# A change to a kernel

A Trainium2 kernel in raw Bass. Each change is traced through the code before it is run; then its result is given, and at the end why.

## The inputs

From the reference program:

~~~python
kernel_name = 'mk_adj_ffn_d1_adj_256_5df999'
_drawn_inputs = setup_inputs
def setup_inputs(seed: int = 0):
    np.random.seed(seed)
    _w = jnp.asarray
    def _rec_inputs():
        import jax
        import jax.numpy as jnp
        _gk = jax.random.key(seed)
        x = -0.000929 + 1 * jax.random.normal(jax.random.fold_in(_gk, 1), (8192, 256), jnp.float32)
        _a = jax.random.bernoulli(jax.random.fold_in(_gk, 2), 0.00195312, (8192, 8192))
        _a = jnp.logical_or(_a, jnp.swapaxes(_a, -1, -2))
        _a = jnp.logical_or(_a, jnp.eye(8192, dtype=bool))
        adj = _a.astype(jnp.int32)
        return x, adj
    x, adj = _rec_inputs()
    def _L0_gnn_setup():
        import jax, jax.numpy as jnp
        import numpy as np
        N = 4096
        IN_F = 256
        OUT_F = 64
        HEADS = 4
        NEG_SLOPE = 0.2
        key = jax.random.key(seed)
        k1, k2, k3, k4 = jax.random.split(key, 4)
        x = jax.random.normal(k1, (N, IN_F), dtype=jnp.float32)
        W = jax.random.normal(k2, (HEADS, IN_F, OUT_F), dtype=jnp.float32) * (1.0 / np.sqrt(IN_F))
        a = jax.random.normal(k3, (HEADS, 2 * OUT_F), dtype=jnp.float32) * (1.0 / np.sqrt(2 * OUT_F))
        adj_matrix = jax.random.randint(k4, (N, N), 0, 2, dtype=jnp.int32)
        return {'x': x, 'W': W, 'a': a, 'adj_matrix': adj_matrix}
    _L0_gnn_all = _L0_gnn_setup()
    _L0_gnn_in = {k: v for k, v in _L0_gnn_all.items() if k in ('W', 'a', )}
    del _L0_gnn_all
    def _L0_ffn_setup():
        import jax, jax.numpy as jnp
        import numpy as np
        E = 8
        K = 2
        D = 256
        H = 512
        DOUT = 256
        EPS = 1e-05
        key = jax.random.key(seed)
        ks = jax.random.split(key, 9)
        s = 0.02
        return {'x': jax.random.normal(ks[0], (4, 8192, D), jnp.float32), 'gamma': 1.0 + 0.05 * jax.random.normal(ks[1], (D,), jnp.float32), 'beta': 0.05 * jax.random.normal(ks[2], (D,), jnp.float32), 'Wr': 0.01 * jax.random.normal(ks[3], (D, E), jnp.float32), 'br': jnp.zeros((E,), jnp.float32), 'W1': s * jax.random.normal(ks[4], (E, D, H), jnp.float32), 'b1': s * jax.random.normal(ks[5], (E, H), jnp.float32), 'W2': s * jax.random.normal(ks[6], (E, H, DOUT), jnp.float32), 'b2': s * jax.random.normal(ks[7], (E, DOUT), jnp.float32)}
    _L0_ffn_all = _L0_ffn_setup()
    _L0_ffn_in = {k: v for k, v in _L0_ffn_all.items() if k in ('gamma', 'beta', 'Wr', 'br', 'W1', 'b1', 'W2', 'b2', )}
    del _L0_ffn_all
    return {
        "x": x,
        "adj": adj,
        "L0_gnn_W": _L0_gnn_in["W"],
        "L0_gnn_a": _L0_gnn_in["a"],
        "L0_ffn_gamma": _L0_ffn_in["gamma"],
        "L0_ffn_beta": _L0_ffn_in["beta"],
        "L0_ffn_Wr": _L0_ffn_in["Wr"],
        "L0_ffn_br": _L0_ffn_in["br"],
        "L0_ffn_W1": _L0_ffn_in["W1"],
        "L0_ffn_b1": _L0_ffn_in["b1"],
        "L0_ffn_W2": _L0_ffn_in["W2"],
        "L0_ffn_b2": _L0_ffn_in["b2"],
    }
def setup_inputs(seed=0):
    import zlib
    import numpy as np
    out = dict(_drawn_inputs(seed))
    spreads = {'L0_ffn_br': (0.0, 0.1)}
    factors = {'L0_ffn_gamma': 5.943, 'L0_ffn_beta': 5.066, 'L0_ffn_b1': 8.0, 'L0_ffn_b2': 4.321}
    for name, (base, spread) in spreads.items():
        noise = np.random.default_rng([zlib.crc32(name.encode()), seed]).standard_normal(out[name].shape)
        drawn = base * np.exp(spread * noise) if base else spread * noise
        out[name] = jnp.asarray(drawn.astype(out[name].dtype))
    for name, factor in factors.items():
        out[name] = (out[name] * factor).astype(out[name].dtype)
    return out
~~~

## The kernel

This version passes the check below. Parts that the changes do not touch are left out, as marked.

~~~python
from contextlib import ExitStack
import concourse.bass as bass
from concourse import mybir
F32 = mybir.dt.float32
F32R = mybir.dt.float32r
BF16 = mybir.dt.bfloat16
F16 = mybir.dt.float16
F8 = mybir.dt.float8e4
F8W = mybir.dt.float8e5
U32 = mybir.dt.uint32
ALU = mybir.AluOpType
ACT = mybir.ActivationFunctionType
AX = mybir.AxisListType.X
RMAX = bass.bass_isa.ReduceOp.max
P = 128
SLOPE = 0.2
LN_EPS = 1e-5
SHARP = 2.0 ** 80
TIE = 2.0 ** 20
HALF_TOP = 2.0 ** 14
TILES = 4
CH = TILES * P
# ... lines 23 to 26 left out
    rows = s_dram.rearrange("(u h) n -> u h n", u=1)[:, :, c * CH:(c + 1) * CH].broadcast_to([P, H, CH])
# ... lines 28 to 30 left out
    rows = adj8.rearrange("(c i) (l j) -> c l i j", i=CH, j=CH // 2)
# ... lines 32 to 36 left out
def cast_rows(pool, adj, adj8, casts, k):
# ... lines 38 to 42 left out
    pool.dma_start(to[c, m // (CASTS // 2), p0:p0 + P // (CASTS // 2)],
                   adj.rearrange("(k p q) j -> k p q j", q=2, p=P // (CASTS // 2))[k]).then_inc(casts[c % 2], 16)
def make_identity(nc, pool, ident, written):
    nc.gpsimd.memset(ident[:, :], 0.0).then_inc(written, 1)
    pool.wait_ge(written, 1)
    nc.gpsimd.affine_select(out=ident[:, :], in_=ident[:, :], compare_op=ALU.not_equal, fill=1.0,
                            base=0, pattern=[[-1, P]], channel_multiplier=1).then_inc(written, 1)
def past(c, n):
    return not isinstance(c, int) or c >= n
def turns(eng, chunks, ring, step):
    for slot in range(ring):
        step(0, slot)
# ... lines 55 to 61 stand in the diff
    RING = 4
    HO, G = H * O, 2 * H
    HALF = TILES // 2
    cE, cF, dsharp, ndst = (keep[name] for name in ("cE", "cF", "dsharp", "ndst"))
    with ExitStack() as ctx:
        def sb(name, shape, dt=F32):
            return ctx.enter_context(nc.sbuf_tensor(name, shape, dt))
        def ps(name, shape, dt=F32):
            return ctx.enter_context(nc.psum_tensor(name, shape, dt))
        def sem(name):
            return ctx.enter_context(nc.semaphore(name))
        ident = sb("p_ident", [P, P])
        ones = sb("p_ones", [P, P])
# ... lines 75 to 100 left out
        score = [sb(f"p_score{k}", [G, CH]) for k in range(2)]
        blank = sb("p_blank", [P, TILES, slots.shape[1]])
        psX = [ps(f"p_psX{k}", [P, KD, CH]) for k in range(2)]
        psS = [ps(f"p_psS{k}", [G, CH]) for k in range(2)]
# ... lines 105 to 109 left out
        s_const = sem("p_const")
# ... lines 111 to 128 left out
        s_sps = sem("p_scores_in_psum")
        s_score = sem("p_scores_ready")
# ... lines 131 to 135 left out
        s_exp = sem("p_factor_exps")
# ... lines 137 to 174 left out
        def _(sp):
# ... lines 176 to 182 left out
            def store(c):
                sp.wait_ge(s_score, c + 1)
                sp.dma_start(s_dram[:, c * CH:(c + 1) * CH], score[c % 2][0:H, :]).then_inc(s_sst[c % 2], 16)
# ... lines 186 to 191 left out
                    store(c - RING - 2)
# ... lines 193 to 199 stand in the diff
                load_src(sp, s_dram, ahead, c, H)
            sp.wait_ge(casts[0], 16 * CASTS)
            for Q in range(len(ahead["raw"])):
                load_raw(sp, adj8, ahead, Q)
            sp.wait_ge(filled, 16)
        @block.vector
        def _(dve):
            tt = nc.vector.tensor_tensor
            def fold():
                dve.wait_ge(s_w, 16 * KD)
                whole = "p k n -> p (k n)"
                tt(wsq[:, :, :].rearrange(whole), wext[:, :, :].rearrange(whole), wext[:, :, :].rearrange(whole),
                   ALU.mult).then_inc(s_sq, 1)
# ... lines 213 to 328 left out
            def root(c):
                act.wait_ge(s_aggr, c + 1)
                if c >= 2:
                    act.wait_ge(s_rstd, c - 1)
                act.sem_inc(s_carry, 1)
                nc.scalar.activation(std[c % 2][:, :], meanvar[c % 2][:, :, 1], ACT.Sqrt,
                                     bias=eps[:, 0:1]).then_inc(s_std, 1)
# ... lines 336 to 345 left out
            def turned(c):
                act.wait_ge(s_xps, c + 1)
                nc.scalar.activation(xnT(c), psX[c % 2][:, :, :], ACT.Copy).then_inc(s_xT, 1)
            def scored(c):
                act.wait_ge(s_sps, c + 1)
                if c >= 2:
                    act.wait_ge(s_sst[c % 2], 16 * (c // 2))
                    act.wait_ge(s_dps, c - 1)
                act.sem_inc(s_carry, 1)
                nc.scalar.activation(score[c % 2][:, :], psS[c % 2][:, :], ACT.Copy).then_inc(s_score, 1)
# ... lines 356 to 390 left out
        def _(pe):
            def turn(c):
                k = c % 2
                pe.wait_ge(s_xnD, c + 1)
                pe.wait_ge(s_xnA, c + 1)
                if c >= 2:
                    pe.wait_ge(s_xT, c - 1)
                pe.sem_inc(s_carry, 1)
                for t in range(TILES):
                    for kd in range(KD):
                        last = nc.tensor.transpose(psX[k][:, kd, t * P:(t + 1) * P],
                                                   xn[k][:, t, kd * P:(kd + 1) * P], ident[:, :])
                last.then_inc(s_xps, 1)
            def scores(c):
                pe.wait_ge(s_xT, c + 1)
                if c == 0:
                    pe.wait_ge(s_fold, 3 * KD)
                if c >= 2:
                    pe.wait_ge(s_score, c - 1)
                pe.sem_inc(s_carry, 1)
                for kd in range(KD):
                    last = nc.tensor.matmul(psS[c % 2][:, :], wsd[:, kd, :], xnT(c)[:, kd, :],
                                            start=(kd == 0), stop=(kd == KD - 1))
                last.then_inc(s_sps, 1)
# ... lines 415 to 435 left out
            for c in range(NC):
                turn(c)
                if c:
                    scores(c - 1)
                if c >= 2:
                    flip(c - 2)
            scores(NC - 1)
            flip(NC - 2)
# ... lines 444 to 450 stand in the diff
    COLS = QT * P
    QUADS = N // COLS
    TOTAL = NC * QUADS
    O1 = O + 1
    WIDE = 2 * O1
    TH = TILES * H
# ... lines 457 to 463 stand in the diff
    cE, cF, dsharp, ndst = (keep[name] for name in ("cE", "cF", "dsharp", "ndst"))
    with ExitStack() as ctx:
        def sb(name, shape, dt=F32):
            return ctx.enter_context(nc.sbuf_tensor(name, shape, dt))
        def sem(name):
            return ctx.enter_context(nc.semaphore(name))
# ... lines 470 to 493 left out
        s_post = sem("g_post_steps")
# ... lines 495 to 501 stand in the diff
        def by_act(Q):
# ... lines 503 to 525 left out
        def _(sp):
            def turn(Q):
                c = Q // QUADS
                if Q % QUADS == 0:
                    sp.wait_ge(casts[c % 2], 16 * CASTS * (c // 2 + 1))
                if Q >= RAWS:
                    A_ready(sp, Q - RAWS)
                load_raw(sp, adj8, ahead, Q)
            part = N // COPIES
            blanks = 1
            for Q in range(TOTAL):
                c, q = Q // QUADS, Q % QUADS
                if Q + RAWS < TOTAL:
                    turn(Q + RAWS)
# ... lines 540 to 553 stand in the diff
                pool.wait_ge(s_post, STEPS * (c + 1))
                pool.wait_ge(s_copied, 16 * COPIES)
                pool.dma_start(x1_v[c], packed.rearrange("p (b q d) -> p b q d", b=2, q=2),
                               accum_op=ALU.add).then_inc(s_out, 16)
# ... lines 558 to 699 left out
        def _(pe):
            def products(c, turn, q):
                for bank in range(NB):
# ... lines 703 to 712 left out
                    for jj in range(QT):
                        for h, lo, hi in ((LAST, 0, O1), (0, 0, WIDE), (LAST, O1, WIDE), (1, 0, WIDE), (2, 0, WIDE)):
                            rows = V[:, QT * q + jj, term, h, :, :].rearrange("p a o -> p (a o)")
                            at = WIDE * h
                            last = nc.tensor.matmul(acc[:, bank, at:at + hi - lo], mask[:, h, jj, t * P:(t + 1) * P],
                                                    rows[:, lo:hi], start=(q == 0 and jj == 0 and h == LAST and lo == 0),
                                                    stop=(q == QUADS - 1 and jj == QT - 1 and h == 2),
                                                    skip_group_check=True)
                    if q == QUADS - 1 and bank < NB - 1:
                        last.then_inc(s_bank, 1)
                last.then_inc(s_used, 1)
# ... lines 724 to 737 stand in the diff
            return ctx.enter_context(nc.sbuf_tensor(name, shape, dt))
        def sem(name):
            return ctx.enter_context(nc.semaphore(name))
        ident = sb("r_ident", [P, P])
# ... lines 742 to 748 stand in the diff
        meanvar = [sb(f"r_meanvar{k}", [P, TILES, 2]) for k in range(RING)]
        std = [sb(f"r_std{k}", [P, TILES]) for k in range(RING)]
# ... lines 751 to 789 stand in the diff
        s_gb = sem("r_gamma_beta_loaded")
        s_small = sem("r_small_loaded")
# ... lines 792 to 797 left out
        s_rstd = sem("r_rstd_ready")
# ... lines 799 to 832 stand in the diff
            make_identity(nc, pool, ident, s_id)
            nc.gpsimd.memset(eps2[:, :], LN_EPS * LN_EPS).then_inc(s_const, 1)
# ... lines 835 to 863 stand in the diff
            def root(c):
                k = c % RING
                act.wait_ge(s_aggr, c + 1)
                nc.scalar.activation(std[k][:, :], meanvar[k][:, :, 1], ACT.Sqrt, bias=eps2[:, 0:1],
                                     scale=1.0 + LN_EPS).then_inc(s_std, 1)
            def turned(c):
                k = c % 2
                act.wait_ge(s_xps, c + 1)
# ... lines 872 to 891 stand in the diff
            def measure(c):
# ... lines 893 to 902 left out
            def normalise(c):
                k = c % RING
                dve.wait_ge(s_std, c + 1)
                nc.vector.reciprocal(rstd[k][:, :], std[k][:, :]).then_inc(s_rstd, 1)
                dve.wait_ge(s_rstd, c + 1)
                for t in range(TILES):
# ... lines 909 to 978 stand in the diff
                k = c % 2
                pe.wait_ge(s_nrm, c + 1)
                if c >= 2:
                    pe.wait_ge(s_xT, c - 1)
                for t in range(TILES):
                    for kd in range(KD):
# ... lines 985 to 1019 stand in the diff
        def sb(name, shape, dt=F32):
            return ctx.enter_context(nc.sbuf_tensor(name, shape, dt))
        def sem(name):
            return ctx.enter_context(nc.semaphore(name))
# ... lines 1024 to 1030 stand in the diff
        w1l = [sb(f"e_w1l{k}", [P, KD, HID], F32R) for k in range(2)]
# ... lines 1032 to 1035 left out
        rows = [sb(f"e_rows{k}", [P, TILES, W]) for k in range(RING)]
        xT = [sb(f"e_xT{k}", [P, KD, CH]) for k in range(2)]
# ... lines 1038 to 1048 left out
        s_own = sem("e_table_loaded")
        s_colps = sem("e_cols_in_psum")
        s_cols = sem("e_cols_ready")
        s_rows = [sem(f"e_rows_loaded{k}") for k in range(RING)]
# ... lines 1053 to 1072 left out
        slots_v = slots.rearrange("(c t p) f -> c p t f", p=P, t=TILES)
        block = ctx.enter_context(nc.Block())
        @block.sync
        def _(sp):
# ... lines 1077 to 1088 stand in the diff
                if t:
                    sp.wait_ge(s_w1l, t)
                sp.dma_start(w1raw.rearrange("p (k n) -> p k n", k=KD),
                             w1[bass.ds(e, 1), :, :].rearrange("u (k p) n -> p (u k) n", p=P)).then_inc(s_w1, 16)
                if t:
                    sp.wait_ge(s_w2l, t)
                sp.dma_start(w2raw.rearrange("p (k n) -> p k n", k=M),
                             w2[bass.ds(e, 1), :, :].rearrange("u (k p) n -> p (u k) n", p=P)).then_inc(s_w2, 16)
# ... lines 1097 to 1134 left out
            def turned(t):
                k = t % 2
                act.wait_ge(s_xps, t + 1)
                if t >= 2:
                    act.wait_ge(s_xl, t - 1)
                for kd in range(KD):
                    last = copy(xT[k][:, kd, :], psX[:, kd, :], ACT.Identity, bias=cols[:, KD + kd:KD + kd + 1],
                                scale=cols[:, kd:kd + 1])
                last.then_inc(s_xT, 1)
# ... lines 1144 to 1224 left out
        def _(pe):
            def turn(t):
                pe.wait_ge(s_rows[t % RING], 16 * (t // RING) + 16)
                if t:
                    pe.wait_ge(s_xT, t)
                for j in range(TILES):
                    for kd in range(KD):
                        last = nc.tensor.transpose(psX[:, kd, j * P:(j + 1) * P],
                                                   rows[t % RING][:, j, kd * P:(kd + 1) * P], ident[:, :])
                last.then_inc(s_xps, 1)
# ... lines 1235 to 1269 left out
            for n in range(M * NS):
# ... lines 1271 to 1274 left out
                second(n)
def layer(nc, x, adj, gnn_w, gnn_a, gamma, beta, wr, br, w1, b1, w2, b2, out):
    N, D = x.shape
    H, _, O = gnn_w.shape
    NE = w1.shape[0]
    NT = N // P
# ... lines 1281 to 1288 stand in the diff
        casts = [graph.enter_context(nc.semaphore(f"adj_rows_cast{k}")) for k in range(2)]
        filled = graph.enter_context(nc.semaphore("slots_blanked"))
        V_flat = sb("V", [P, NT * 2 * H * 2 * (O + 1)], F16)
        V = V_flat[:, :].rearrange("p (n f h a o) -> p n f h a o", n=NT, f=2, h=H, a=2)
        keep = {name: sb(name, [P, NT, H]) for name in ("cE", "cF", "dsharp")}
        keep["ndst"] = sb("ndst", [P, NT])
        keep["V_flat"] = V_flat
        ahead = {"raw": [sb(f"raw{k}", [P, 2, CH, 2], F8W) for k in range(3)],
# ... lines 1297 to 1306 stand in the diff
    import numpy as _np
# ... lines 1308 to 1320 left out
~~~

## The check

Each version is built for the chip and then run in the instruction-level simulator with its race detector on. The run must end, and the outputs must be finite and agree with the reference within bounds. A version can fail by a data race, a semaphore race, a deadlock, NaN or inf, wrong values, a read of memory that it has not written, or a refusal by the build. The simulator fills memory that was never written with NaN and refuses most reads of bytes that still belong to an earlier tile.

## Change 1, to the kernel above

~~~diff
--- before.py
+++ after.py
@@ -55,7 +55,7 @@
     with eng.Fori(1, chunks // ring) as i:
         for slot in range(ring):
             step(i, slot)
-def project(nc, x, adj, adj8, casts, gnn_w, gnn_a, s_dram, slots, filled, V, keep, ahead):
+def project(nc, x, adj, adj8, casts, gnn_w, gnn_a, s_dram, slots, filled, spare, V, keep, ahead):
     N, D = x.shape
     H, _, O = gnn_w.shape
     NT, NC, KD = N // P, N // CH, D // P
@@ -193,7 +193,7 @@
             for c in range(NC - RING - 2, NC):
                 store(c)
             sp.wait_ge(s_blank, 2)
-            sp.dma_start(slots[0:CH, :].rearrange("(t p) f -> p t f", p=P), blank[:, :, :]).then_inc(filled, 16)
+            sp.dma_start(slots[spare:spare + CH, :].rearrange("(t p) f -> p t f", p=P), blank[:, :, :]).then_inc(filled, 16)
             for k in range(2):
                 sp.wait_ge(s_sst[k], 16 * (NC // 2))
             for c in range(2):
@@ -444,7 +444,7 @@
             flip(NC - 1)
             for c in range(NC):
                 products(c)
-def attend(nc, x, adj, adj8, casts, filled, s_dram, x1_dram, slots, V, keep, ahead, H, O):
+def attend(nc, x, adj, adj8, casts, filled, s_dram, x1_dram, slots, spare, V, keep, ahead, H, O):
     N = adj.shape[0]
     NT, NC = N // P, N // CH
     QT = 4
@@ -457,7 +457,7 @@
     NG = 2 * TH
     NB = 2 * TILES
     LAST = H - 1
-    SLOT_TILES = slots.shape[0] // CH
+    BLANKS = (slots.shape[0] - spare) // CH
     RAWS, SETS, PAIR = 3, 3, 2
     DENS = 5
     STEPS = 3
@@ -495,7 +495,7 @@
         s_out = sem("g_x1_added")
         s_carry = sem("g_wait_carrier")
         x1_v = token_rows(x1_dram[0:N, :])
-        slots_v = slots.rearrange("(c a r) f -> c a (r f)", a=16, r=CH // 16)
+        slots_v = slots[spare:, :].rearrange("(c a r) f -> c a (r f)", a=16, r=CH // 16)
         sums_v = sums[:, :, :].rearrange("p (n t h) o -> p h n t o", h=H, n=2)
         packed = bass.AP(sums[:, 0, 0:1].tensor, sums[:, 0, 0:1].offset,
                          [list(sums[:, 0, 0:1].ap[0]), [1, TH * O]])
@@ -540,14 +540,14 @@
                 if Q % 2 == 1 and Q // 2 < COPIES:
                     at = slice(Q // 2 * part, (Q // 2 + 1) * part)
                     sp.dma_start(x1_dram[at, :], x[at, :]).then_inc(s_copied, 16)
-                if Q % 6 == 5 and blanks < SLOT_TILES:
+                if Q % 6 == 5 and blanks < BLANKS:
                     sp.dma_start(slots_v[blanks], slots_v[0]).then_inc(filled, 16)
                     blanks += 1
                 if q == QUADS - 1 and c + 2 < NC:
                     sp.wait_ge(s_step, QUADS * (c + 1))
                     sp.wait_ge(s_cmp, QUADS * (c + 1))
                     load_src(sp, s_dram, ahead, c + 2, H)
-            sp.wait_ge(filled, 16 * SLOT_TILES)
+            sp.wait_ge(filled, 16 * BLANKS)
         @block.gpsimd
         def _(pool):
             def add(c):
@@ -724,14 +724,17 @@
             for c in range(NC):
                 for q in range(QUADS):
                     products(c, c, q)
-def route(nc, x1_dram, slots, table, gamma, beta, wr, br, N):
+def route(nc, x1_dram, slots, table, gamma, beta, wr, br, N, NS):
     D = x1_dram.shape[1]
     NE = wr.shape[1]
     NT, NC, KD = N // P, N // CH, D // P
-    SLOT_TILES = slots.shape[0] // CH
-    STEPS_E = N // CH
+    REGION = N // CH + 1
     W = slots.shape[1]
     RING = 4
+    GROUP = 2
+    GT = GROUP * TILES
+    NG = NC // GROUP
+    SEATS = 2 * NE
     BIG = 1e30
     with ExitStack() as ctx:
         def sb(name, shape, dt=F32):
@@ -742,7 +745,7 @@
         gb = sb("r_gamma_beta", [2 * KD, P])
         cols = sb("r_cols", [P, 2 * KD])
         wrs = sb("r_wr", [P, KD, NE])
-        brow = sb("r_br", [P, NE])
+        bcol = sb("r_br", [NE, 1])
         eps2 = sb("r_eps2", [P, 1])
         xs = [sb(f"r_xs{k}", [P, TILES, D]) for k in range(RING)]
         stats = [sb(f"r_stats{k}", [P, TILES, 6]) for k in range(RING)]
@@ -751,39 +754,40 @@
         rstd = [sb(f"r_rstd{k}", [P, TILES]) for k in range(RING)]
         rows = sb("r_rows", [P, NT, W])
         xT = [sb(f"r_xT{k}", [P, KD, CH]) for k in range(2)]
-        logits = sb("r_logits", [P, NT, NE])
-        rest = sb("r_rest", [P, NT, NE])
-        tmp = sb("r_tmp", [P, NT, NE])
-        first = sb("r_first", [P, NT, NE])
-        second = sb("r_second", [P, NT, NE])
-        both = sb("r_both", [P, NT, NE])
-        best = sb("r_best", [P, 2, NT])
-        rank = sb("r_rank", [P, 2, NT])
-        gap = sb("r_gap", [P, NT])
-        onep = sb("r_onep", [P, NT])
-        wtop = sb("r_wtop", [P, 2, NT])
+        score = [sb(f"r_score{k}", [NE, CH]) for k in range(2)]
+        tmp = sb("r_tmp", [P, GT, NE])
+        first = [sb(f"r_first{k}", [P, GT, NE]) for k in range(2)]
+        rest = sb("r_rest", [P, GT, NE])
+        second = [sb(f"r_second{k}", [P, GT, NE]) for k in range(2)]
+        both = [sb(f"r_both{k}", [P, GT, NE], BF16) for k in range(2)]
+        best = sb("r_best", [P, 2, GT])
+        rank = sb("r_rank", [P, 2, GT])
+        gap = [sb(f"r_gap{k}", [P, GT]) for k in range(3)]
         rev = sb("r_rev", [P, NE])
-        carry = sb("r_carry", [P, NE, NT])
-        upto = sb("r_upto", [P, NE, NT])
-        place = sb("r_place", [P, NT, NE])
-        tri = sb("r_tri", [P, P])
-        ones = sb("r_ones", [P, P])
-        levels = sb("r_levels", [P, STEPS_E])
-        over = sb("r_over", [P, NE, STEPS_E])
+        tri = sb("r_tri", [P, P], BF16)
+        ones = sb("r_ones", [P, P], BF16)
+        start0 = sb("r_region_starts", [P, NE])
+        place = [sb(f"r_place{k}", [P, GT + 1, NE]) for k in range(2)]
+        slot = sb("r_slot", [P, 2, NT], U32)
         count = sb("r_count", [P, NE])
-        ends = sb("r_ends", [P, NE])
-        base = sb("r_base", [P, NE])
-        tiles = sb("r_tiles", [P, SLOT_TILES])
-        past_end = sb("r_past_end", [P, SLOT_TILES, NE])
-        owner = sb("r_owner", [P, SLOT_TILES])
-        owner_i = sb("r_owner_i", [P, SLOT_TILES], U32)
-        totals = sb("r_totals", [P, NE, NT])
-        slot_f = sb("r_slot_f", [P, 2, NT])
-        slot = sb("r_slot", [P, 2, NT], U32)
+        levels = sb("r_levels", [P, REGION - 1])
+        over = sb("r_over", [P, NE, REGION - 1])
+        sizes = sb("r_sizes", [P, SEATS])
+        homes = sb("r_homes", [P, SEATS + 1])
+        ends = sb("r_ends", [P, SEATS])
+        moves = sb("r_moves", [P, SEATS])
+        hops = sb("r_hops", [P, SEATS])
+        unit = sb("r_unit", [P, SEATS])
+        tiles = sb("r_tiles", [P, NS])
+        past_end = sb("r_past_end", [P, NS, SEATS])
+        picked = sb("r_picked", [P, NS, SEATS])
+        found = sb("r_found", [P, 2, NS])
+        table_i = sb("r_table", [P, 2, NS], U32)
+        fill_i = sb("r_fill", [P, NE], U32)
         psX = [ctx.enter_context(nc.psum_tensor(f"r_psX{k}", [P, KD, CH], F32)) for k in range(2)]
+        psS = ctx.enter_context(nc.psum_tensor("r_psS", [NE, CH], F32))
         psL = ctx.enter_context(nc.psum_tensor("r_psL", [P, NT, NE], F32))
-        psW = ctx.enter_context(nc.psum_tensor("r_psW", [P, NT, NE], F32))
-        psT = ctx.enter_context(nc.psum_tensor("r_psT", [P, NT, NE], F32))
+        psW = ctx.enter_context(nc.psum_tensor("r_psW", [P, GT + 1, NE], F32))
         psC = ctx.enter_context(nc.psum_tensor("r_psC", [P, 2 * KD], F32))
         s_id = sem("r_identity")
         s_const = sem("r_const")
@@ -799,34 +803,48 @@
         s_nrm = sem("r_rows_ready")
         s_xps = sem("r_xT_in_psum")
         s_xT = sem("r_xT_ready")
+        s_sps = sem("r_scores_in_psum")
+        s_score = sem("r_scores_ready")
         s_lg = sem("r_logits_in_psum")
         s_v = sem("r_vector_steps")
         s_gap = sem("r_gap_ready")
-        s_exp = sem("r_exp_ready")
         s_both = sem("r_picks_ready")
         s_pos = sem("r_positions_in_psum")
+        s_placed = sem("r_places_ready")
         s_slot = sem("r_slots_ready")
-        s_gate = sem("r_gate_written")
-        s_owner = sem("r_owner_ready")
+        s_gate1 = sem("r_first_gates")
+        s_gate2 = sem("r_second_gates")
+        s_table = sem("r_table_ready")
+        s_fill = sem("r_fill_starts_ready")
+        s_filled = sem("r_tails_blanked")
         s_tab = sem("r_table_stored")
         s_sc1 = sem("r_first_scattered")
         s_sc2 = sem("r_second_scattered")
         s_carry = sem("r_wait_carrier")
         x1_v = x1_dram[0:N, :].rearrange("(c t p) d -> c p t d", p=P, t=TILES)
+        blank = slots[NE * REGION * CH:(NE * REGION + 1) * CH, :].rearrange("(a r) f -> a (r f)", a=16)
         block = ctx.enter_context(nc.Block())
+        def of(g):
+            return slice(GT * g, GT * (g + 1))
         @block.sync
         def _(sp):
             sp.dma_start(xs[0][:, :, :], x1_v[0]).then_inc(s_x[0], 16)
             sp.dma_start(gb[0:KD, :], gamma.rearrange("(k p) -> k p", p=P)).then_inc(s_gb, 16)
             sp.dma_start(gb[KD:2 * KD, :], beta.rearrange("(k p) -> k p", p=P)).then_inc(s_gb, 16)
             sp.dma_start(wrs[:, :, :], wr.rearrange("(k p) e -> p k e", p=P)).then_inc(s_small, 16)
-            sp.dma_start(brow[:, :], br.rearrange("(u e) -> u e", u=1).broadcast_to([P, NE])).then_inc(s_small, 16)
+            sp.dma_start(bcol[:, :], br.rearrange("(e u) -> e u", u=1)).then_inc(s_small, 16)
             for c in range(1, NC):
                 if c >= RING:
                     sp.wait_ge(s_nrm, c - RING + 1)
                 sp.dma_start(xs[c % RING][:, :, :], x1_v[c]).then_inc(s_x[c % RING], 16)
-            sp.wait_ge(s_owner, 1)
-            sp.dma_start(table, owner_i[0:1, :]).then_inc(s_tab, 16)
+            sp.wait_ge(s_fill, 1)
+            for e in range(NE):
+                at = sp.value_load(fill_i[0:1, e:e + 1], min_val=0, max_val=NE * REGION * CH - CH)
+                sp.dma_start(slots[bass.ds(at, CH), :].rearrange("(a r) f -> a (r f)", a=16),
+                             blank).then_inc(s_filled, 16)
+            sp.wait_ge(s_table, 2)
+            sp.dma_start(table, table_i[0:1, :, :].rearrange("p a n -> p (a n)")).then_inc(s_tab, 16)
+            sp.wait_ge(s_filled, 16 * NE)
             sp.wait_ge(s_tab, 16)
         @block.gpsimd
         def _(pool):
@@ -835,29 +853,42 @@
             nc.gpsimd.memset(ones[:, :], 1.0).then_inc(s_const, 1)
             nc.gpsimd.iota(rev[:, :], pattern=[[-1, NE]], base=NE, channel_multiplier=0,
                            allow_small_or_imprecise_dtypes=True).then_inc(s_const, 1)
-            nc.gpsimd.iota(levels[:, :], pattern=[[CH, STEPS_E]], base=0, channel_multiplier=0,
+            nc.gpsimd.iota(start0[:, :], pattern=[[REGION * CH, NE]], base=0, channel_multiplier=0,
                            allow_small_or_imprecise_dtypes=True).then_inc(s_const, 1)
-            nc.gpsimd.iota(tiles[:, :], pattern=[[1, SLOT_TILES]], base=0, channel_multiplier=0,
+            nc.gpsimd.iota(levels[:, :], pattern=[[CH, REGION - 1]], base=CH, channel_multiplier=0,
                            allow_small_or_imprecise_dtypes=True).then_inc(s_const, 1)
-            nc.gpsimd.memset(carry[:, :, :], 1.0).then_inc(s_const, 1)
-            pool.wait_ge(s_const, 6)
-            nc.gpsimd.memset(carry[:, :, 0:1], 0.0).then_inc(s_const, 1)
+            nc.gpsimd.iota(tiles[:, :], pattern=[[1, NS]], base=0, channel_multiplier=0,
+                           allow_small_or_imprecise_dtypes=True).then_inc(s_const, 1)
+            nc.gpsimd.iota(homes[:, 0:SEATS], pattern=[[0, 2], [REGION, NE]], base=0, channel_multiplier=0,
+                           allow_small_or_imprecise_dtypes=True).then_inc(s_const, 1)
+            nc.gpsimd.memset(homes[:, SEATS:SEATS + 1], float(NE * REGION)).then_inc(s_const, 1)
+            nc.gpsimd.memset(sizes[:, :], 1.0).then_inc(s_const, 1)
+            nc.gpsimd.memset(unit[:, :], 1.0).then_inc(s_const, 1)
+            nc.gpsimd.memset(hops[:, :], 1.0).then_inc(s_const, 1)
+            nc.gpsimd.iota(rows[:, :, D].bitcast(U32), pattern=[[P, NT]], base=0,
+                           channel_multiplier=1).then_inc(s_const, 1)
+            pool.wait_ge(s_const, 12)
+            nc.gpsimd.memset(hops[:, NE - 1:NE], float(1 - NE)).then_inc(s_const, 1)
             nc.gpsimd.affine_select(out=tri[:, :], in_=ones[:, :], compare_op=ALU.is_gt, fill=0.0, base=0,
                                     pattern=[[1, P]], channel_multiplier=-1).then_inc(s_const, 1)
-            nc.gpsimd.iota(rows[:, :, D].bitcast(U32), pattern=[[P, NT]], base=0,
-                           channel_multiplier=1).then_inc(s_const, 1)
-            pool.wait_ge(s_const, 9)
-            pool.wait_ge(s_nrm, NC)
-            pool.wait_ge(s_slot, 1)
-            pool.wait_ge(s_gate, 1)
-            for t in range(NT):
-                nc.gpsimd.indirect_dma_start(out=slots, out_offset=bass.IndirectOffsetOnAxis(slot[:, 0, t:t + 1], 0),
-                                             in_=rows[:, t, :], in_offset=None).then_inc(s_sc1, 16)
-            pool.wait_ge(s_slot, 2)
-            pool.wait_ge(s_gate, 2)
-            for t in range(NT):
-                nc.gpsimd.indirect_dma_start(out=slots, out_offset=bass.IndirectOffsetOnAxis(slot[:, 1, t:t + 1], 0),
-                                             in_=rows[:, t, :], in_offset=None).then_inc(s_sc2, 16)
+            pool.wait_ge(s_const, 14)
+            def scatter(g, k, landed):
+                for t in range(GT * g, GT * (g + 1)):
+                    nc.gpsimd.indirect_dma_start(out=slots,
+                                                 out_offset=bass.IndirectOffsetOnAxis(slot[:, k, t:t + 1], 0),
+                                                 in_=rows[:, t, :], in_offset=None).then_inc(landed, 16)
+            for g in range(NG):
+                pool.wait_ge(s_nrm, GROUP * (g + 1))
+                pool.wait_ge(s_slot, 2 * g + 1)
+                pool.wait_ge(s_gate1, g + 1)
+                scatter(g, 0, s_sc1)
+                if g:
+                    pool.wait_ge(s_slot, 2 * g)
+                    pool.wait_ge(s_gate2, g)
+                    scatter(g - 1, 1, s_sc2)
+            pool.wait_ge(s_slot, 2 * NG)
+            pool.wait_ge(s_gate2, NG)
+            scatter(NG - 1, 1, s_sc2)
             pool.wait_ge(s_sc2, 16 * NT)
         @block.scalar
         def _(act):
@@ -872,20 +903,43 @@
                 if c == 0:
                     act.wait_ge(s_cols, 1)
                 if c >= 2:
-                    act.wait_ge(s_lg, c - 1)
+                    act.wait_ge(s_sps, c - 1)
                 for kd in range(KD):
                     last = nc.scalar.activation(xT[k][:, kd, :], psX[k][:, kd, :], ACT.Identity,
                                                 bias=cols[:, KD + kd:KD + kd + 1], scale=cols[:, kd:kd + 1])
                 last.then_inc(s_xT, 1)
+            def scored(c):
+                k = c % 2
+                act.wait_ge(s_sps, c + 1)
+                if c == 0:
+                    act.wait_ge(s_small, 32)
+                if c >= 2:
+                    act.wait_ge(s_lg, c - 1)
+                nc.scalar.activation(score[k][:, :], psS[:, :], ACT.Identity, bias=bcol[:, 0:1],
+                                     scale=1.0).then_inc(s_score, 1)
+            def first_gates(g):
+                act.wait_ge(s_gap, g + 1)
+                if g == 0:
+                    act.wait_ge(s_const, 14)
+                nc.scalar.activation(rows[:, of(g), D + 1], gap[g % 3][:, :], ACT.Sigmoid).then_inc(s_gate1, 1)
+            def second_gates(g):
+                act.wait_ge(s_sc1, 16 * GT * (g + 1))
+                nc.scalar.activation(rows[:, of(g), D + 1], gap[g % 3][:, :], ACT.Sigmoid,
+                                     scale=-1.0).then_inc(s_gate2, 1)
             act.wait_ge(s_const, 1)
-            for c in range(NC):
-                root(c)
-                if c >= 2:
-                    turned(c - 2)
-            turned(NC - 2)
-            turned(NC - 1)
-            act.wait_ge(s_gap, 1)
-            nc.scalar.activation(gap[:, :], gap[:, :], ACT.Exp).then_inc(s_exp, 1)
+            for i in range(NC + 2):
+                if i < NC:
+                    root(i)
+                if i >= 2:
+                    turned(i - 2)
+                    scored(i - 2)
+                if i >= 2 * GROUP + 1 and i % GROUP == 1:
+                    first_gates((i - 2 * GROUP - 1) // GROUP)
+                if i >= 3 * GROUP + 1 and i % GROUP == 1:
+                    second_gates((i - 3 * GROUP - 1) // GROUP)
+            first_gates(NG - 1)
+            for g in range(NG - 2, NG):
+                second_gates(g)
         @block.vector
         def _(dve):
             tt, ts, stt = nc.vector.tensor_tensor, nc.vector.tensor_scalar, nc.vector.scalar_tensor_tensor
@@ -909,70 +963,82 @@
                     last = ts(rows[:, TILES * c + t, 0:D], xs[k][:, t, :], meanvar[k][:, t, 0:1],
                               rstd[k][:, t:t + 1], ALU.subtract, ALU.mult)
                 last.then_inc(s_nrm, 1)
+            steps = 0
+            def done(instruction):
+                nonlocal steps
+                steps += 1
+                instruction.then_inc(s_v, 1)
+                dve.wait_ge(s_v, steps)
+            three = [P, GT, NE]
+            def per_expert(row):
+                return row.unsqueeze(1).broadcast_to(three)
+            def per_token(col):
+                return col.unsqueeze(2).broadcast_to(three)
+            def pick(scores, k, chosen):
+                done(nc.vector.tensor_reduce(best[:, k, :], scores, AX, ALU.max))
+                done(tt(tmp[:, :, :], scores, per_token(best[:, k, :]), ALU.is_equal))
+                done(tt(tmp[:, :, :], tmp[:, :, :], per_expert(rev[:, :]), ALU.mult))
+                done(nc.vector.tensor_reduce(rank[:, k, :], tmp[:, :, :], AX, ALU.max))
+                done(tt(chosen, per_token(rank[:, k, :]), per_expert(rev[:, :]), ALU.is_equal))
+            def choose(g):
+                one, two = first[g % 2][:, :, :], second[g % 2][:, :, :]
+                logits = psL[:, of(g), :]
+                dve.wait_ge(s_lg, GROUP * (g + 1))
+                if g == 0:
+                    dve.wait_ge(s_const, 14)
+                pick(logits, 0, one)
+                done(stt(out=rest[:, :, :], in0=one, scalar=-BIG, in1=logits, op0=ALU.mult, op1=ALU.add))
+                pick(rest[:, :, :], 1, two)
+                if g >= 2:
+                    dve.wait_ge(s_pos, g - 1)
+                tt(both[g % 2][:, :, :], one, two, ALU.add).then_inc(s_both, 1)
+                if g >= 3:
+                    dve.wait_ge(s_gate2, g - 2)
+                tt(gap[g % 3][:, :], best[:, 0, :], best[:, 1, :], ALU.subtract).then_inc(s_gap, 1)
+            def locate(g):
+                run = start0[:, :] if g == 0 else place[(g - 1) % 2][:, GT, :]
+                at = place[g % 2]
+                dve.wait_ge(s_pos, g + 1)
+                tt(at[:, :, :], psW[:, :, :], run.unsqueeze(1).broadcast_to([P, GT + 1, NE]),
+                   ALU.add).then_inc(s_placed, 1)
+                dve.wait_ge(s_placed, g + 1)
+                for k, chosen in enumerate((first, second)):
+                    done(tt(rest[:, :, :], chosen[g % 2][:, :, :], at[:, 0:GT, :], ALU.mult))
+                    nc.vector.tensor_reduce(slot[:, k, of(g)], rest[:, :, :], AX, ALU.add).then_inc(s_slot, 1)
+                    dve.wait_ge(s_slot, 2 * g + k + 1)
             dve.wait_ge(s_colps, 1)
             nc.vector.tensor_copy(cols[:, :], psC[:, :]).then_inc(s_cols, 1)
             for c in range(NC):
                 measure(c)
                 if c:
                     normalise(c - 1)
+                if c >= 2 * GROUP and c % GROUP == 0:
+                    choose((c - 2 * GROUP) // GROUP)
+                if c >= 2 * GROUP and c % GROUP == 1:
+                    locate((c - 2 * GROUP) // GROUP)
             normalise(NC - 1)
-            steps = 0
-            def done(instruction):
-                nonlocal steps
-                steps += 1
-                instruction.then_inc(s_v, 1)
-                dve.wait_ge(s_v, steps)
-            three = [P, NT, NE]
-            def per_expert(row):
-                return row.unsqueeze(1).broadcast_to(three)
-            def per_token(col):
-                return col.unsqueeze(2).broadcast_to(three)
-            def pick(scores, k, chosen):
-                done(nc.vector.tensor_reduce(best[:, k, :], scores[:, :, :], AX, ALU.max))
-                done(tt(tmp[:, :, :], scores[:, :, :], per_token(best[:, k, :]), ALU.is_equal))
-                done(tt(tmp[:, :, :], tmp[:, :, :], per_expert(rev[:, :]), ALU.mult))
-                done(nc.vector.tensor_reduce(rank[:, k, :], tmp[:, :, :], AX, ALU.max))
-                done(tt(chosen[:, :, :], per_token(rank[:, k, :]), per_expert(rev[:, :]), ALU.is_equal))
-            dve.wait_ge(s_small, 32)
-            dve.wait_ge(s_const, 9)
-            dve.wait_ge(s_lg, NC)
-            done(tt(logits[:, :, :], psL[:, :, :], per_expert(brow[:, :]), ALU.add))
-            pick(logits, 0, first)
-            done(stt(out=rest[:, :, :], in0=first[:, :, :], scalar=-BIG, in1=logits[:, :, :],
-                     op0=ALU.mult, op1=ALU.add))
-            pick(rest, 1, second)
-            tt(gap[:, :], best[:, 1, :], best[:, 0, :], ALU.subtract).then_inc(s_gap, 1)
-            tt(both[:, :, :], first[:, :, :], second[:, :, :], ALU.add).then_inc(s_both, 1)
-            dve.wait_ge(s_exp, 1)
-            done(ts(onep[:, :], gap[:, :], 1.0, None, ALU.add))
-            done(nc.vector.reciprocal(wtop[:, 0, :], onep[:, :]))
-            done(tt(wtop[:, 1, :], gap[:, :], wtop[:, 0, :], ALU.mult))
-            nc.vector.tensor_copy(rows[:, :, D + 1], wtop[:, 0, :]).then_inc(s_gate, 1)
-            dve.wait_ge(s_pos, 1)
-            done(nc.vector.tensor_copy(totals[:, :, :], psT[:, :, :].rearrange("p t e -> p e t")))
-            done(nc.vector.tensor_tensor_scan(upto[:, :, :].rearrange("p e t -> p (e t)"),
-                                              carry[:, :, :].rearrange("p e t -> p (e t)"),
-                                              totals[:, :, :].rearrange("p e t -> p (e t)"), 0.0, ALU.mult, ALU.add))
-            done(tt(over[:, :, :], upto[:, :, NT - 1:NT].broadcast_to([P, NE, STEPS_E]),
-                    levels[:, :].unsqueeze(1).broadcast_to([P, NE, STEPS_E]), ALU.is_gt))
-            done(nc.vector.tensor_reduce(count[:, :], over[:, :, :], AX, ALU.add))
-            done(nc.vector.tensor_tensor_scan(ends[:, :], ones[:, 0:NE], count[:, :], 0.0, ALU.mult, ALU.add))
-            done(tt(base[:, :], ends[:, :], count[:, :], ALU.subtract))
-            done(ts(base[:, :], base[:, :], float(CH), None, ALU.mult))
-            done(tt(place[:, :, :], upto[:, :, :].rearrange("p e t -> p t e"),
-                    totals[:, :, :].rearrange("p e t -> p t e"), ALU.subtract))
-            done(tt(place[:, :, :], place[:, :, :], psW[:, :, :], ALU.add))
-            done(tt(place[:, :, :], place[:, :, :], per_expert(base[:, :]), ALU.add))
-            for k, chosen in enumerate((first, second)):
-                done(tt(rest[:, :, :], chosen[:, :, :], place[:, :, :], ALU.mult))
-                done(nc.vector.tensor_reduce(slot_f[:, k, :], rest[:, :, :], AX, ALU.add))
-                nc.vector.tensor_copy(slot[:, k, :], slot_f[:, k, :]).then_inc(s_slot, 1)
-            done(tt(past_end[:, :, :], tiles[:, :].unsqueeze(2).broadcast_to([P, SLOT_TILES, NE]),
-                    ends[:, :].unsqueeze(1).broadcast_to([P, SLOT_TILES, NE]), ALU.is_ge))
-            done(nc.vector.tensor_reduce(owner[:, :], past_end[:, :, :], AX, ALU.add))
-            ts(owner_i[:, :], owner[:, :], float(NE - 1), None, ALU.min).then_inc(s_owner, 1)
-            dve.wait_ge(s_sc1, 16 * NT)
-            nc.vector.tensor_copy(rows[:, :, D + 1], wtop[:, 1, :]).then_inc(s_gate, 1)
+            for g in range(NG - 2, NG):
+                choose(g)
+                locate(g)
+            upto = place[(NG - 1) % 2][:, GT, :]
+            nc.vector.tensor_copy(fill_i[:, :], upto).then_inc(s_fill, 1)
+            done(tt(count[:, :], upto, start0[:, :], ALU.subtract))
+            done(tt(over[:, :, :], count[:, :].unsqueeze(2).broadcast_to([P, NE, REGION - 1]),
+                    levels[:, :].unsqueeze(1).broadcast_to([P, NE, REGION - 1]), ALU.is_ge))
+            done(nc.vector.tensor_reduce(sizes[:, 0:NE], over[:, :, :], AX, ALU.add))
+            done(tt(homes[:, NE:SEATS], homes[:, NE:SEATS], sizes[:, 0:NE], ALU.add))
+            done(nc.vector.tensor_tensor_scan(ends[:, :], unit[:, :], sizes[:, :], 0.0, ALU.mult, ALU.add))
+            done(tt(moves[:, :], homes[:, 1:SEATS + 1], homes[:, 0:SEATS], ALU.subtract))
+            done(tt(moves[:, :], moves[:, :], sizes[:, :], ALU.subtract))
+            all_seats = [P, NS, SEATS]
+            done(tt(past_end[:, :, :], tiles[:, :].unsqueeze(2).broadcast_to(all_seats),
+                    ends[:, :].unsqueeze(1).broadcast_to(all_seats), ALU.is_ge))
+            for k, change in enumerate((hops, moves)):
+                done(tt(picked[:, :, :], past_end[:, :, :], change[:, :].unsqueeze(1).broadcast_to(all_seats),
+                        ALU.mult))
+                done(nc.vector.tensor_reduce(found[:, k, :], picked[:, :, :], AX, ALU.add))
+            ts(table_i[:, 0, :], found[:, 0, :], float(NE - 1), None, ALU.min).then_inc(s_table, 1)
+            tt(table_i[:, 1, :], found[:, 1, :], tiles[:, :], ALU.add).then_inc(s_table, 1)
         @block.tensor
         def _(pe):
             def turn(c):
@@ -985,35 +1051,57 @@
                         last = nc.tensor.transpose(psX[k][:, kd, t * P:(t + 1) * P],
                                                    rows[:, TILES * c + t, kd * P:(kd + 1) * P], ident[:, :])
                 last.then_inc(s_xps, 1)
-            def score(c):
+            def scores(c):
                 k = c % 2
                 pe.wait_ge(s_xT, c + 1)
+                if c:
+                    pe.wait_ge(s_score, c)
+                for kd in range(KD):
+                    last = nc.tensor.matmul(psS[:, :], wrs[:, kd, :], xT[k][:, kd, :], start=(kd == 0),
+                                            stop=(kd == KD - 1))
+                last.then_inc(s_sps, 1)
+            def logits(c):
+                pe.wait_ge(s_score, c + 1)
                 for t in range(TILES):
-                    for kd in range(KD):
-                        last = nc.tensor.matmul(psL[:, TILES * c + t, :], xT[k][:, kd, t * P:(t + 1) * P],
-                                                wrs[:, kd, :], start=(kd == 0), stop=(kd == KD - 1))
+                    last = nc.tensor.transpose(psL[:, TILES * c + t, :], score[c % 2][:, t * P:(t + 1) * P],
+                                               ident[0:NE, 0:NE])
                 last.then_inc(s_lg, 1)
+            def positions(g):
+                pe.wait_ge(s_both, g + 1)
+                if g:
+                    pe.wait_ge(s_placed, g)
+                chosen = both[g % 2]
+                nc.tensor.matmul(psW[:, 0:GT, :].rearrange("p t e -> p (t e)"), tri[:, :],
+                                 chosen[:, :, :].rearrange("p t e -> p (t e)"), start=True, stop=False,
+                                 skip_group_check=True)
+                for t in range(GT):
+                    last = nc.tensor.matmul(psW[:, t + 1:GT + 1, :], ones[:, :],
+                                            chosen[:, t:t + 1, :].broadcast_to([P, GT - t, NE]), start=False,
+                                            stop=(t == GT - 1), skip_group_check=True)
+                last.then_inc(s_pos, 1)
             pe.wait_ge(s_id, 2)
             pe.wait_ge(s_gb, 32)
             nc.tensor.transpose(psC[:, :], gb[:, :], ident[0:2 * KD, 0:2 * KD]).then_inc(s_colps, 1)
             pe.wait_ge(s_small, 32)
-            for c in range(NC):
-                turn(c)
-                if c:
-                    score(c - 1)
-            score(NC - 1)
-            pe.wait_ge(s_const, 9)
-            pe.wait_ge(s_both, 1)
-            every = both[:, :, :].rearrange("p t e -> p (t e)")
-            nc.tensor.matmul(psW[:, :, :].rearrange("p t e -> p (t e)"), tri[:, :], every, start=True, stop=True)
-            nc.tensor.matmul(psT[:, :, :].rearrange("p t e -> p (t e)"), ones[:, :], every,
-                             start=True, stop=True).then_inc(s_pos, 1)
-def experts(nc, slots, table, gamma, beta, w1, b1, w2, b2, out):
+            pe.wait_ge(s_const, 14)
+            for i in range(NC):
+                if i >= 2 * GROUP + 1 and i % GROUP == 1:
+                    positions((i - 2 * GROUP - 1) // GROUP)
+                if i >= 2:
+                    logits(i - 2)
+                turn(i)
+                if i:
+                    scores(i - 1)
+            logits(NC - 2)
+            scores(NC - 1)
+            logits(NC - 1)
+            for g in range(NG - 2, NG):
+                positions(g)
+def experts(nc, slots, table, NS, gamma, beta, w1, b1, w2, b2, out):
     N, DO = out.shape
     NE, D, HID = w1.shape
     W = slots.shape[1]
     KD, M = D // P, HID // P
-    NS = slots.shape[0] // CH
     RING = 4
     AHEAD = 2
     with ExitStack() as ctx:
@@ -1024,7 +1112,7 @@
         ident = sb("e_ident", [P, P])
         gb = sb("e_gamma_beta", [2 * KD, P])
         cols = sb("e_cols", [P, 2 * KD])
-        owner = sb("e_owner", [1, NS], U32)
+        owner = sb("e_owner", [1, 2 * NS], U32)
         w1raw = sb("e_w1raw", [P, KD * HID])
         w2raw = sb("e_w2raw", [P, M * DO])
         w1h = [sb(f"e_w1h{k}", [P, KD, HID], F32R) for k in range(2)]
@@ -1077,12 +1165,14 @@
             def load_rows(t):
                 if t >= RING:
                     sp.wait_ge(s_add[t % 2], 16 * TILES * ((t - RING) // 2 + 1))
-                sp.dma_start(rows[t % RING][:, :, :], slots_v[t]).then_inc(s_rows[t % RING], 16)
+                at = sp.value_load(owner[0:1, NS + t:NS + t + 1], min_val=0, max_val=slots.shape[0] // CH - 1)
+                sp.dma_start(rows[t % RING][:, :, :],
+                             slots_v[bass.ds(at, 1)].rearrange("u p t f -> p (u t) f")).then_inc(s_rows[t % RING], 16)
             sp.dma_start(owner[:, :], table).then_inc(s_own, 16)
             sp.dma_start(gb[0:KD, :], gamma.rearrange("(k p) -> k p", p=P)).then_inc(s_gb, 16)
             sp.dma_start(gb[KD:2 * KD, :], beta.rearrange("(k p) -> k p", p=P)).then_inc(s_gb, 16)
+            sp.wait_ge(s_own, 16)
             load_rows(0)
-            sp.wait_ge(s_own, 16)
             for t in range(NS):
                 k = t % 2
                 e = sp.value_load(owner[0:1, t:t + 1], min_val=0, max_val=NE - 1)
@@ -1281,8 +1371,9 @@
     NS = 2 * N // CH + NE - 1
     s_dram = nc.dram_tensor("src_scratch", [H, N], F32, kind="Internal").ap()
     adj8 = nc.dram_tensor("adj_scratch", [N, N // 2], BF16, kind="Internal").ap()
-    slots = nc.dram_tensor("slot_scratch", [NS * CH, D + 2], F32, kind="Internal").ap()
-    table = nc.dram_tensor("owner_scratch", [1, NS], U32, kind="Internal").ap()
+    spare = NE * (N + CH)
+    slots = nc.dram_tensor("slot_scratch", [spare + (NE - 1) * CH, D + 2], F32, kind="Internal").ap()
+    table = nc.dram_tensor("owner_scratch", [1, 2 * NS], U32, kind="Internal").ap()
     with ExitStack() as graph:
         def sb(name, shape, dt=F32):
             return graph.enter_context(nc.sbuf_tensor(name, shape, dt))
@@ -1297,10 +1388,10 @@
                  "src": [sb(f"src{k}", [P, H, CH]) for k in range(2)],
                  "raw_turned": [graph.enter_context(nc.semaphore(f"raw_turned{k}")) for k in range(3)],
                  "src_loaded": [graph.enter_context(nc.semaphore(f"src_loaded{k}")) for k in range(2)]}
-        project(nc, x, adj, adj8, casts, gnn_w, gnn_a, s_dram, slots, filled, V, keep, ahead)
-        attend(nc, x, adj, adj8, casts, filled, s_dram, out, slots, V, keep, ahead, H, O)
-    route(nc, out, slots, table, gamma, beta, wr, br, N)
-    experts(nc, slots, table, gamma, beta, w1, b1, w2, b2, out)
+        project(nc, x, adj, adj8, casts, gnn_w, gnn_a, s_dram, slots, filled, spare, V, keep, ahead)
+        attend(nc, x, adj, adj8, casts, filled, s_dram, out, slots, spare, V, keep, ahead, H, O)
+    route(nc, out, slots, table, gamma, beta, wr, br, N, NS)
+    experts(nc, slots, table, NS, gamma, beta, w1, b1, w2, b2, out)
 _INS = ["x", "adj", "L0_gnn_W", "L0_gnn_a", "L0_ffn_gamma", "L0_ffn_beta", "L0_ffn_Wr", "L0_ffn_br",
         "L0_ffn_W1", "L0_ffn_b1", "L0_ffn_W2", "L0_ffn_b2"]
 def kernel(**inputs):
~~~

### Trace

1. Hunks in order.
- `project` takes `spare` and blanks `slots[spare:spare + CH]`.
- `attend` takes `spare`; `slots_v` starts at `spare`, and the copies count to `BLANKS`.
- `route` constants: REGION, GROUP, GT, NG, SEATS.
- `route` buffers: new `score`, per-group `first/second/both/gap/place`, seat tables; PSUM `psS`, `psW [P, 9, 8]`; `psT` goes.
- `route` semaphores: `s_sps`, `s_score`, `s_placed`, `s_gate1`, `s_gate2`, `s_table`, `s_fill`, `s_filled`.
- SP loads `bcol`, copies a blank tail per expert, stores a two-part table.
- Pool has new constants and scatters by group.
- ACT gains `scored`, `first_gates`, `second_gates`.
- DVE gains `choose`, `locate` and the seat arithmetic.
- PE gains `scores`, `logits`, `positions`.
- `experts` loads rows by table; `layer` resizes `slots` and `table`.

2. Sizes. N=8192, CH=512, NC=16, NT=64, NE=8, W=258, NS=39, REGION=17, GT=8, NG=8, SEATS=16. `spare = 8*(8192+512)` = 69632 = 8·17·512, so blank tile 136 is `slots[spare]`. `slots` has 73216 rows, 143 tiles, and BLANKS = 7. `attend` still waits `16 * BLANKS`; tile 0 comes from `project`, six from copies. The trip `Q % 6 == 5` supplies those six easily. These names agree.

3. Can a region overflow? An expert holds at most 8192 tokens. The tail copy goes from `start + count` for 512 rows, ending at most at start + 8704, the next region's start. The last one begins at 7·8704+8192 = 69120, which equals `max_val`. Scattered rows lie below `upto`, the tail above it, so bytes are disjoint.

4. Seat table. `levels` are 512..8192, so `sizes[0:8]` is floor(count/512). Seats 8..15 hold one partial tile each at `homes + sizes`. Moves telescope: tile = t + homes[s] − ends[s−1]. After seat 7 `hops` is −7, so seat 8 has owner 0. Counts total 16384: floors sum to at least 25, giving at least 33 tiles and at most 6 spare tiles (136..141) of 7. If floors sum to 32 the total is 40 against NS=39, but every partial tile is then blank, so losing the last is harmless. Every row read has been written.

5. Pool constants. Counting `s_const`: eps2 1, ones 2, rev 3, start0 4, levels 5, tiles 6, homes 7 and 8, sizes 9, unit 10, hops 11, rows 12; then the hops fix 13 and tri 14. The waits on 12 and 14 match. The homes iota has 2·8 = 16 elements, as the output does.

6. PSUM. `psX` takes 4 banks, `psS`, `psL`, `psW`, `psC` one each: 8 in all. `positions`: the `start=True` matmul on columns 0..63 clears bits over the whole bank, as the Trainium skill's PSUM page says; the `ones` matmul at t=0 then writes slots 1..8, adding in 1..7 and overwriting slot 8. Later t add. Slot 8 is the group total. `both` in BF16 holds 0 or 1, exact. `positions(g+1)` waits `s_placed` ≥ g+1 before rewriting `psW`. Right.

7. Can the loops lock? DVE c=4 runs `choose(0)`, needing `s_lg` ≥ 2: PE i=3 gives it. PE i=5 `positions(0)` needs `s_both` ≥ 1: DVE c=4. DVE c=5 `locate(0)` needs `s_pos` ≥ 1, reached after PE i=4, which needs `normalise(4)` and, through ACT, `measure(5)`; both stand before `locate(0)`. ACT i=7 `second_gates(0)` needs 128 on `s_sc1`, and Pool's `scatter(0, 0)` needs slot 1 and gate1 1, from DVE c=5 and ACT i=5. DVE c=10 `choose(3)` needs gate2 ≥ 1, from ACT i=7. Tail: ACT ends with `first_gates(7)`, `second_gates(6)`, `(7)`; Pool's last scatter needs slot 16 and gate2 8. No cycle.

8. `psL` is one bank for all groups. Formerly DVE read it after `s_lg` ≥ NC. Now `choose(0)` reads it after 2. Does PE write then? PE i=4 runs `logits(2)` with only `s_score` ≥ 3 as its wait; `positions(0)`, which waits `s_both`, comes at i=5. So `logits(2)` is not ordered against `choose(0)`'s reads: other columns, same bank and quadrants. The Trainium skill's PSUM page calls this a collision if simultaneous. In time, PE i=3 `turn(3)` waits for `normalise(3)`, immediately before `choose(0)`; eight transposes, `scores(2)` and ACT's `scored(2)` still stand before `logits(2)`. DVE's last read of `psL` in `choose(0)` is its sixth small instruction. Overlap looks unlikely on a normal timeline, but nothing forbids it. It stays open as a possible bank conflict; the bytes themselves are disjoint.

9. Gate columns. `scatter(g, 0, s_sc1)` reads `rows[:, t, :]` including column D+1, and `second_gates(g)` overwrites that column. The guard is `act.wait_ge(s_sc1, 16 * GT * (g + 1))`, 128 for g=0. Can other increments meet 128? Pool's order is scatter(0,0), scatter(1,0), scatter(0,1). The second needs `s_nrm` ≥ 4, `s_slot` ≥ 3 and `s_gate1` ≥ 2. ACT at i=7 issues `first_gates(1)` before `second_gates(0)`, so gate1 reaches 2 with no wait on `s_sc1` passed. `s_slot` 3 comes from `locate(1)` at DVE c=7; `choose(1)` waits neither gate2 nor `s_sc1` (its `g >= 3` guard is off).

10. Thus eight DMAs of group 1 may be in flight together with eight of group 0, all adding to `s_sc1`. The DMA page of the Trainium skill says that 16 engines finish independently and that DMAs sharing a semaphore can fill one another's counts. Example: one engine lags on the last group-0 DMA and is one increment short, while faster engines have posted for group 1; the value reaches 128, ACT writes `rows[:, 0:8, D + 1]`, and the lagging scatter may still read it. Issue on one Pool queue does not order completion.

11. Same check in a middle trip: g=3 waits 512 at ACT i=13, after `first_gates(4)` in the same trip; scatter(4,0) needs gate1 ≥ 5 and slot ≥ 9, and Pool reaches it after scatter(2,1). The gate2 it has consumed is 3, proving only the wait at 384. The overlap persists. The last, g=7, waits 1024, the full total, which is sound. The passing code waited `16 * NT` for the whole total, and other DMA streams such as `s_sst[c % 2]` and `s_x[c % RING]` alternate semaphores.

12. Remaining. `s_filled` is waited only at its total 128. `s_small` at 32 and `s_gb` at 32 are totals. The table store waits `s_table` ≥ 2. In `experts`, `load_rows(0)` now stands behind `s_own` ≥ 16, and `owner` has 78 words as stored. `slot` is a reduce straight into U32, 4-byte values below 2^24, exact. DVE's `done` waits each step, and `rest` reuse in `locate` is held by `s_slot`.

13. Weighing. Arithmetic, capacity, space and liveness close. Two orders do not: the intermediate wait on `s_sc1`, which group 1's increments can help to meet, and the shared bank of `psL`. The second is met earlier but concerns different bytes and is unlikely to coincide; the first is a plain ambiguous wait on a semaphore, present for seven groups. The forecast is a semaphore race at `second_gates`, with the `psL` bank conflict as runner-up.

Verdict before the run: it fails with a semaphore race (chance of passing: 30 in 100).

### Result

The version was refused by the build.

~~~text
ValueError: Not accumulating in float32! This might be a precision bug. Fix or silence `with nc.allow_low_precision(reason=...):`
  line 1393, in layer: route(nc, out, slots, table, gamma, beta, wr, br, N, NS)
  line 943, in route: @block.vector
  line 1018, in _: locate((c - 2 * GROUP) // GROUP)
  line 1007, in locate: nc.vector.tensor_reduce(slot[:, k, of(g)], rest[:, :, :], AX, ALU.add).then_inc(s_slot, 1)
~~~

## Trying a fix

The build refuses an add reduction whose output is not float32, unless it stands under `with nc.allow_low_precision(reason=...):`, as the message says. The named line, in `locate`, writes `slot[:, k, of(g)]`, and `slot` is declared `[P, 2, NT]` in U32. It is reached first at c=5, where g is 0 and k is 0. The earlier version reduced into the float32 `slot_f` and let `tensor_copy` convert; the change dropped `slot_f` and joined the two instructions. Step 12 accepted that because the values are exact, but the build judges the output dtype. The repair has to supply a float32 output for the sum and a separate conversion before `s_slot` rises. A group-sized `slot_f` does both. The other printed add reductions of the change write `sizes` and `found`, both float32; `fill_i` and `table_i` are written by a copy and elementwise instructions, so they need no change.

~~~diff
--- before.py
+++ after.py
@@ -769,4 +769,5 @@
         start0 = sb("r_region_starts", [P, NE])
         place = [sb(f"r_place{k}", [P, GT + 1, NE]) for k in range(2)]
+        slot_f = sb("r_slot_f", [P, 2, GT])
         slot = sb("r_slot", [P, 2, NT], U32)
         count = sb("r_count", [P, NE])
@@ -1005,5 +1006,6 @@
                 for k, chosen in enumerate((first, second)):
                     done(tt(rest[:, :, :], chosen[g % 2][:, :, :], at[:, 0:GT, :], ALU.mult))
-                    nc.vector.tensor_reduce(slot[:, k, of(g)], rest[:, :, :], AX, ALU.add).then_inc(s_slot, 1)
+                    done(nc.vector.tensor_reduce(slot_f[:, k, :], rest[:, :, :], AX, ALU.add))
+                    nc.vector.tensor_copy(slot[:, k, of(g)], slot_f[:, k, :]).then_inc(s_slot, 1)
                     dve.wait_ge(s_slot, 2 * g + k + 1)
             dve.wait_ge(s_colps, 1)
~~~

The sum now lands in float32 and the copy converts it, as before the change. `done` orders the copy behind the sum, and the wait on `s_slot` orders the next use of `slot_f`; its counts stay 2·g+k+1. The new buffer takes 64 bytes per partition. The larger risk is what the refusal hid: the intermediate wait on `s_sc1` while group 1's scatters add to it, and the bank of `psL` shared by `logits` and `choose`. Chance of passing: 42 in 100.

The patched version failed with a data race.

~~~text
PsumBankConflict: PSUM bank conflict (core 0): PE WRITE(r_psL) and the earlier DVE READ(r_psL) both use PSUM bank 5, partitions 0-31, and nothing orders them: the earlier instruction is DVE instruction #2380 and engine PE is only synchronized with DVE instructions through #2374. Two engines may not access one 2048-byte PSUM bank within the same 32-partition quadrant at the same time, reads included and whether or not their bytes overlap (here partitions 0-127 on DVE and 0-127 on PE): the bank is one single-ported RAM per partition and the hardware does not arbitrate. On trn2 the NEFF runs to completion and NRT reports TRAINIUM_NC_ERROR_TYPE_PSUM_COLLISION (NRT_EXEC_COMPLETED_WITH_ERR, code 1004), a colliding read can return corrupted data and a colliding Activation or DVE write is mostly dropped; measured for every pairing of a PE write, an Activation read or write and a DVE read or write in one block, clean across quadrants and across banks. Order the two with a semaphore wait, or put them on different banks. (neuron-cc's scheduler fences such pairs, in a pass concourse does not run
~~~

### A second try, on top of the first

The first repair held: the build accepts the sums, and a fault that the refusal hid now shows, the one of step 8. PE writes `r_psL` while a DVE read of bank 5 is unordered; PE is synchronized with DVE only through #2374, and the read is #2380. `choose(g)` reads `psL` up to its `stt`, while `logits(2g + 2)` waits only for `s_score`. All groups share the bank. `s_both` rises after those reads, so the first transpose of each group has to wait for `s_both` at `c // GROUP`; `choose` already waits for `s_lg`, and the eight banks leave no second one. The open fault of steps 9 to 11 is mended too: group g+1's scatters can fill the count on `s_sc1`. Two semaphores by parity suffice, because group g+2 scatters only after `first_gates(g + 2)`, which ACT issues after `second_gates(g)`.

~~~diff
--- before.py
+++ after.py
@@ -820,5 +820,5 @@
         s_filled = sem("r_tails_blanked")
         s_tab = sem("r_table_stored")
-        s_sc1 = sem("r_first_scattered")
+        s_sc1 = [sem(f"r_first_scattered{k}") for k in range(2)]
         s_sc2 = sem("r_second_scattered")
         s_carry = sem("r_wait_carrier")
@@ -883,5 +883,5 @@
                 pool.wait_ge(s_slot, 2 * g + 1)
                 pool.wait_ge(s_gate1, g + 1)
-                scatter(g, 0, s_sc1)
+                scatter(g, 0, s_sc1[g % 2])
                 if g:
                     pool.wait_ge(s_slot, 2 * g)
@@ -925,5 +925,5 @@
                 nc.scalar.activation(rows[:, of(g), D + 1], gap[g % 3][:, :], ACT.Sigmoid).then_inc(s_gate1, 1)
             def second_gates(g):
-                act.wait_ge(s_sc1, 16 * GT * (g + 1))
+                act.wait_ge(s_sc1[g % 2], 16 * GT * (g // 2 + 1))
                 nc.scalar.activation(rows[:, of(g), D + 1], gap[g % 3][:, :], ACT.Sigmoid,
                                      scale=-1.0).then_inc(s_gate2, 1)
@@ -1065,4 +1065,6 @@
             def logits(c):
                 pe.wait_ge(s_score, c + 1)
+                if c >= GROUP and c % GROUP == 0:
+                    pe.wait_ge(s_both, c // GROUP)
                 for t in range(TILES):
                     last = nc.tensor.transpose(psL[:, TILES * c + t, :], score[c % 2][:, t * P:(t + 1) * P],
~~~

PE and DVE now take turns on `psL`. No cycle forms: `logits(2)` at i=4 waits for `choose(0)`, which needs `logits(1)` at i=3; in the tail `logits(14)` waits for `choose(6)`, which needs `logits(13)`. Each parity of `s_sc1` gets four groups, so the last waits are 512, its totals. One semaphore is added. What remains is a fault in the new tail copies, table or row loads that no run has reached yet. Chance of passing: 77 in 100.

The patched version passed the check.

The run confirms that the three repairs together pass, though not on a chip; the `s_sc1` split was never tested alone. The patch cures the bank conflict but orders somewhat more than the bank needs: `s_both` rises only after the second `pick`, while the last `psL` read is the `stt`. Copying `psL` to an SBUF tile would not remove the need for an order, since PE would then have to wait for the copy. The first try said that the repair "has to supply a float32 output"; the message also offers `nc.allow_low_precision(reason=...)`, so a float32 output was not the only way past the refusal. "the first transpose of each group has to wait": group 0 needs no wait and gets none.

## Why change 1 failed

The first fault is decided by the builder's rule on accumulation: it looks at the output dtype and not at the values. Before the change, `slot_f` kept the sum in float32.

The second fault is decided by the rule of the Trainium skill's PSUM page, that two engines may not access one bank within one quadrant at the same time, even at disjoint bytes. Before the change, DVE read `psL` only after `s_lg` had reached NC, when PE had no write to it left.

For `s_sc1`, an increment that a wait did not count is safe only if it is ordered after the wait or after the increments that the wait counted. Group 1's scatters were ordered after neither: Pool issues them on `s_gate1` from `first_gates(1)`, which ACT issues before the wait in `second_gates(0)`, and Pool does not wait for `s_sc1`. Before the change the wait was for the whole total.

On a chip. The build refuses this version, so no program exists and nothing reaches a chip.

The trace in hindsight. Step 12 went wrong. It wrote "`slot` is a reduce straight into U32, 4-byte values below 2^24, exact", and took exact values and a 4-byte dtype to make the operand acceptable. The check counts a refusal by the build as a failure, and the step did not ask whether the builder accepts an add-reduction into U32. The first diff removes a reduce into `slot_f` followed by a copy into `slot`, and that removal should have raised the question.

Step 8 found the missing order on `psL`, and the first try's run bore it out. The step and step 13 set it back as unlikely to coincide, but the race detector asks whether anything orders the two accesses, not how likely they are to meet. Steps 9 to 11 rightly found from the code that an order is missing on `s_sc1`, but no run reported it; the patched version gives neighbouring groups separate semaphores. Step 13 ranked a race of the run first, although a refusal by the build precedes any race.

To carry over. When a change removes a float32 intermediate between an add-reduction and an integer tile, check the reduction's output dtype against the builder's low-precision accumulation check. Exact values do not satisfy that check. When a wait for a whole total becomes a wait per group, order another engine's writes for the next group after the reads of this one where both touch the same PSUM bank and quadrant, or put them in different banks; an unlikely overlap still fails.
